# A change to a kernel

A Trainium2 kernel in raw Bass. Each change is traced through the code before it is run; then its result is given, and at the end why.

## The inputs

From the reference program:

~~~python
kernel_name = 'mk_hybrid_d1_jaxref_r8_44caf8'
~~~

The reference program's inputs, by name, type and shape:

~~~text
L0_attn_a_x: float32 [4, 256, 256]
L0_attn_a_wq: float32 [256, 3072]
L0_attn_a_wkv_a: float32 [256, 128]
L0_attn_a_wkv_b: float32 [64, 4096]
L0_attn_a_wo: float32 [2048, 256]
L0_attn_a_kv_norm_w: float32 [64]
L0_attn_b_Wq: float32 [256, 256]
L0_attn_b_Wk: float32 [256, 256]
L0_attn_b_Wv: float32 [256, 256]
L0_attn_b_Wo: float32 [256, 256]
L0_ffn_gate_w: float32 [60, 256]
L0_ffn_shared_gate_w: float32 [1, 256]
L0_ffn_w13: float32 [60, 352, 256]
L0_ffn_w2: float32 [60, 256, 176]
L0_ffn_se_gate_up_w: float32 [1408, 256]
L0_ffn_se_down_w: float32 [256, 704]
~~~

## The kernel

This version passes the check below. Parts that the changes do not touch are left out, as marked.

~~~python
from contextlib import ExitStack
import numpy as np
import concourse.bass as bass
from concourse import mybir
F32 = mybir.dt.float32
BF16 = mybir.dt.bfloat16
I32 = mybir.dt.int32
U32 = mybir.dt.uint32
ALU = mybir.AluOpType
ACT = mybir.ActivationFunctionType
AX = mybir.AxisListType.X
P = 128
# ... lines 13 to 16 left out
HEADS = 16
PAIRS = HEADS // 2
# ... lines 19 to 23 left out
SLOTS = TOP * TOK // P + EXPERTS
SLOT_DEPTH = 4
GATHER_DEPTH = 8
TURNS = SLOTS // SLOT_DEPTH
LN_EPS, RMS_EPS = 1e-5, 1e-6
def build(nc, a, out):
    with ExitStack() as ctx:
# ... lines 31 to 49 left out
        for name, n in (("w_loaded", SLOT_DEPTH), ("x_gathered", SLOT_DEPTH), ("y_stored", SLOT_DEPTH), ("y_gathered", GATHER_DEPTH)):
# ... lines 51 to 53 left out
        with nc.Block() as block:
            @block.sync
            def _(sp):
                sp.dma_start(g["x"][:, :, :], a["x"].rearrange("(n p) d -> p n d", p=P)).then_inc(g["loaded_x"], 16)
                sp.dma_start(g["ident"][:, :], a["ident"]).then_inc(g["loaded_x"], 16)
                sp.dma_start(g["mask"][:, :, :], a["mask"]).then_inc(g["loaded_x"], 16)
                sp.wait_ge(g["loaded_x"], 48)
                for name in LOADS:
                    whole = (slice(None),) * len(a[name].shape)
                    sp.dma_start(g[name][whole], a[name][whole]).then_inc(names[name], 16)
            @block.gpsimd
            def _(pool):
                pool.memset(g["halves"][:, :], -0.5)
        for n, phase in enumerate(PHASES):
            if phase in ("latent", "rotary"):
                attention(nc, g, a, str(n), n, phase == "latent")
# ... lines 70 to 72 left out
        with nc.Block() as block:
            @block.sync
            def _(sp):
                sp.dma_start(out.rearrange("(n p) d -> p n d", p=P), g["x"][:, :, :]).then_inc(stored, 16)
                sp.wait_ge(stored, 16)
PHASES = ["latent", "experts", "rotary", "experts"]
LOADS = ["wq_nopeT", "wkT", "wkv_a", "kv_w", "rope_k", "rope_q", "wq_rope", "wvT", "wo_a", "gate", "se_up", "se_down",
         "count", "w_rot", "rope_b", "wo_b"]
class Norm:
# ... lines 82 to 90 left out
        self.before = before
# ... lines 92 to 111 left out
    def tensor(self, pe, g, banks):
        for m in range(NT // 2):
# ... lines 114 to 118 left out
            last.then_inc(self.sem("turned"), 1)
    def scalar(self, act, g, banks, done):
        for m in range(NT // 2):
            act.wait_ge(self.sem("turned"), self.count("turned", m + 1))
            act.activation(g["xnT"][:, :, m * 256:(m + 1) * 256],
                           banks[m][:, :].rearrange("p (c n) -> p c n", c=DC), ACT.Copy).then_inc(done, 1)
def attention(nc, g, a, tag, before, latent):
    vd = KVR if latent else HD
    KG = 1 if latent else 2
    SCALE = float(NOPE + ROPE) ** -0.5 if latent else float(HD) ** -0.5
    ROT = ROPE if latent else HD
    QUSE = 5 if latent else 3
    TUSE = 4 + PAIRS + (2 if latent else 1) + (0 if latent else 1)
    OC = HEADS * vd // P
    with ExitStack() as ctx:
# ... lines 134 to 156 left out
        if latent:
            wqn = sb("wqn", [P, DC, HEADS * KVR])
            wvo = sb("wvo", [P, PAIRS, D])
# ... lines 160 to 173 left out
        q_read = [sem(f"q_read{i}") for i in range(2)]
        turned = sem("turned")
        t_read = [sem(f"t_read{i}") for i in range(2)]
        q_ready = sem("q_ready")
        kr_ready = sem("kr_ready")
        scored = sem("scored")
        max_done = sem("max_done")
        exp_done = sem("exp_done")
        summed = sem("summed")
        recip = sem("recip")
        o_done = sem("o_done")
        pre_pe = sem("pre_pe")
        pre_act = sem("pre_act")
        pre_dve = sem("pre_dve")
        pre_pool = sem("pre_pool")
        zeroed = sem("zeroed")
        loaded = g["loaded"]
        TB, QB = 2 * TUSE, 2 * QUSE
        WQN_USES = DC * HEADS * KVR // 512
        WVO_USES = PAIRS * D // 512
        def k_slice(b, i, gr):
            if latent:
                return kT[:, bass.ds(b * SEQ, (i + 1) * P)]
            return kT[:, gr, 0:(i + 1) * P]
        def qi(i, n):
# ... lines 199 to 208 stand in the diff
                    pe.wait_ge(g["loaded_x"], 48)
                    pe.wait_ge(loaded["wq_nopeT"], 16)
                    pe.wait_ge(loaded["wkT"], 16)
                    n = 0
                    for c in range(DC):
                        for half in range(2):
                            if n >= 2:
                                pe.wait_ge(pre_act, n - 1)
                            for k in range(8):
                                h = 8 * half + k
                                last = pe.matmul(Q[n % 2][:, k * KVR:(k + 1) * KVR],
                                                 g["wq_nopeT"][:, h, c * P:(c + 1) * P],
                                                 g["wkT"][:, h, :], start=True, stop=True)
                            last.then_inc(pre_pe, 1)
                            n += 1
                    pe.wait_ge(loaded["wvT"], 16)
                    pe.wait_ge(loaded["wo_a"], 16)
                    for m in range(WVO_USES):
                        pe.wait_ge(pre_act, n - 1)
                        for j in range(2):
                            for half in range(2):
                                h = 4 * m + 2 * j + half
# ... lines 231 to 235 left out
                if latent:
                    pe.wait_ge(loaded["wkv_a"], 16)
                    for m in range(2):
                        pe.wait_ge(xnT_done, 2 * m + 2)
                        for t in range(4):
                            for c in range(DC):
                                last = pe.matmul(O[m][:, t * P:(t + 1) * P],
                                                 g["xnT"][:, c, (4 * m + t) * P:(4 * m + t + 1) * P],
                                                 g["wkv_a"][:, c, :], start=(c == 0), stop=(c == DC - 1))
                        last.then_inc(pre_pe, 1)
                    pe.wait_ge(pre_dve, 7)
                    for m in range(2):
                        for t in range(4):
                            last = pe.transpose(T[m][:, t * P:(t + 1) * P], kv[:, 4 * m + t, :], g["ident"][:, :])
                        last.then_inc(pre_pe, 1)
                    pe.wait_ge(pre_act, WQN_USES + WVO_USES + 4)
                    pe.wait_ge(loaded["wq_rope"], 16)
                else:
                    pe.wait_ge(xnT_done, NT // 2)
                    pe.wait_ge(loaded["w_rot"], 16)
                pe.wait_ge(loaded["wo_b" if not latent else "wo_a"], 16)
# ... lines 257 to 282 stand in the diff
                            to = S[n % 2][:, j * 256:j * 256 + w]
                            pe.matmul(to, qT[:, i, h, :], k_slice(b, i, h // 8), start=True, stop=True)
                            last = pe.matmul(S[n % 2][:, j * 256 + i * P:j * 256 + w], g["mask"][:, 0, :],
                                             g["mask"][:, 1, :], start=False, stop=True, skip_group_check=True)
# ... lines 287 to 294 stand in the diff
                                last = pe.transpose(T[u % 2][:, at:at + P], prob[:, n % 2, j, kb * P:(kb + 1) * P],
                                                    g["ident"][:, :])
                        last.then_inc(turned, 1)
# ... lines 298 to 306 stand in the diff
                                at = (j * (i + 1) + kb) * P
                                if latent:
                                    val = kv[:, bass.ds(b * 2 + kb, 1), 0:KVR].rearrange("p a n -> p (a n)")
                                else:
                                    val = v[:, kb, h * HD:(h + 1) * HD]
                                last = pe.matmul(O[p // 4][:, (h % 8) * vd:(h % 8 + 1) * vd],
                                                 probT[:, n % 2, at:at + P], val,
                                                 start=(kb == 0), stop=(kb == i))
                        last.then_inc(summed, 1)
# ... lines 316 to 333 stand in the diff
                                             start=(c == 0), stop=(c == OC - 1))
                        last.then_inc(projected, 1)
                    for i in range(2):
                        pe.wait_ge(staged, b * 2 + i + 1)
                        if latent:
                            project(i, 0, wqn, 0, 512)
                            project(i, 1, g["wq_rope"], 0, 512)
                            project(i, 2, wqn, 512, 512)
                            turn_queries(i, 0)
                            project(i, 3, g["wq_rope"], 512, 512)
                            for gr in range(1, 4):
                                turn_queries(i, gr)
                        else:
# ... lines 347 to 353 stand in the diff
                                                    g["ident"][:, :])
# ... lines 355 to 363 stand in the diff
                            if p < PAIRS:
                                turn_probs(i, p)
                            if p + 2 < PAIRS:
                                scores(i, p + 2)
                            if p > 0:
                                values(i, p - 1)
                        turn_outputs(i)
                        output(i)
            @block.scalar
            def _(act):
                n = 0
                if latent:
                    for c in range(DC):
                        for half in range(2):
                            act.wait_ge(pre_pe, n + 1)
                            act.activation(wqn[:, c, half * 512:(half + 1) * 512], Q[n % 2][:, :],
                                           ACT.Copy).then_inc(pre_act, 1)
                            n += 1
                    for m in range(WVO_USES):
                        act.wait_ge(pre_pe, n + 1)
                        act.activation(wvo[:, 2 * m:2 * m + 2, :],
                                       Q[n % 2][:, :].rearrange("p (j d) -> p j d", j=2),
                                       ACT.Copy).then_inc(pre_act, 1)
                        n += 1
                norm.scalar(act, g, [T[0], T[1], S[0], S[1]], xnT_done)
                if latent:
                    for m in range(2):
                        act.wait_ge(pre_pe, n + 1)
                        act.activation(kvc[:, 4 * m:4 * m + 4, :], O[m][:, :].rearrange("p (t n) -> p t n", t=4),
                                       ACT.Copy).then_inc(pre_act, 1)
                        n += 1
                    for m in range(2):
                        act.wait_ge(pre_pe, n + 1)
                        act.activation(kT[:, m * 512:(m + 1) * 512], T[m][:, :], ACT.Copy).then_inc(pre_act, 1)
                        n += 1
                with act.Fori(0, BATCH) as b:
                    def unrotated(i, half):
                        u = qi(i, 2 * half)
                        act.wait_ge(projected, b * QB + u + 1)
                        act.activation(q[:, i, 8 * half:8 * half + 8, 0:KVR],
                                       Q[u % 2][:, :].rearrange("p (h n) -> p h n", h=8),
# ... lines 405 to 418 stand in the diff
                            last = act.activation(prob[:, n % 2, j, 0:w], S[n % 2][:, j * 256:j * 256 + w], ACT.Exp,
                                                  bias=nmax[:, i, h:h + 1], scale=1.0,
                                                  accum_out=rsum[:, i, h:h + 1])
                        last.then_inc(exp_done, 1)
# ... lines 423 to 429 stand in the diff
                                           ACT.Copy).then_inc(t_read[u % 2], 1)
                    for i in range(2):
                        if latent:
                            unrotated(i, 0)
                            unrotated(i, 1)
                        for gr in range(4):
                            queries(i, gr)
                        for p in range(PAIRS):
                            softmax(i, p)
                        outputs(i)
            @block.gpsimd
            def _(pool):
                if not latent:
                    pool.memset(q[:, :, :, :], 0.0).then_inc(zeroed, 1)
                norm.gpsimd(pool, g)
                if latent:
                    pool.wait_ge(pre_dve, 3)
                    pool.tensor_tensor(rr[:, :], ms2[:, :], g["halves"][:, :], ALU.pow).then_inc(pre_pool, 1)
                for i in range(2):
                    pool.wait_ge(xnT_done, 1)
                    pool.tensor_copy(xs[:, i, :, :], g["xnT"][:, :, i * P:(i + 1) * P]).then_inc(staged, 1)
                pool.wait_ge(xnT_done, NT // 2)
                with pool.Fori(0, BATCH - 1) as b:
                    for i in range(2):
                        pool.wait_ge(projected, b * QB + qi(i, QUSE - 1))
                        pool.tensor_copy(xs[:, i, :, :],
                                         g["xnT"][:, :, bass.ds(b * SEQ + SEQ + i * P, P)]).then_inc(staged, 1)
            @block.vector
            def _(dve):
                norm.vector(dve, g)
                if latent:
                    step = 0
                    def own(ins):
                        nonlocal step
                        ins.then_inc(pre_dve, 1)
                        step += 1
                        dve.wait_ge(pre_dve, step)
                    dve.wait_ge(pre_act, WQN_USES + WVO_USES + 2)
                    own(dve.tensor_tensor(sq[:, :, :], kvc[:, :, 0:KVR], kvc[:, :, 0:KVR], ALU.mult))
                    own(dve.tensor_reduce(ms[:, :], sq[:, :, :], AX, ALU.add))
                    own(dve.tensor_scalar(ms2[:, :], ms[:, :], 1.0 / KVR, RMS_EPS, ALU.mult, ALU.add))
                    dve.wait_ge(pre_pool, 1)
                    dve.wait_ge(loaded["kv_w"], 16)
                    dve.wait_ge(loaded["rope_k"], 16)
                    own(dve.tensor_tensor(sq[:, :, :], kvc[:, :, 0:KVR],
                                          rr[:, :].unsqueeze(2).broadcast_to([P, NT, KVR]), ALU.mult))
                    own(dve.tensor_tensor(kv[:, :, 0:KVR], sq[:, :, :],
                                          g["kv_w"][:, :].unsqueeze(1).broadcast_to([P, NT, KVR]), ALU.mult))
                    raw = kvc[:, :, KVR:P].rearrange("p (b i) n -> p b i n", i=2)
                    r1 = rot1[:, 0, :].rearrange("p (b i n) -> p b i n", b=BATCH, i=2)
                    r2 = rot2[:, 0, :].rearrange("p (b i n) -> p b i n", b=BATCH, i=2)
# ... lines 481 to 486 left out
                                                     sin[:, :, lo:lo + H].broadcast_to([P, BATCH, H]), ALU.mult)
                    own(last)
                    own(dve.tensor_tensor(kv[:, :, KVR:P], rot1[:, 0, :].rearrange("p (t n) -> p t n", t=NT),
                                          rot2[:, 0, :].rearrange("p (t n) -> p t n", t=NT), ALU.add))
                    dve.wait_ge(loaded["rope_q"], 16)
                else:
                    dve.wait_ge(loaded["rope_b"], 16)
                    dve.wait_ge(zeroed, 1)
                with dve.Fori(0, BATCH) as b:
                    def rotate_latent(i, half):
                        u = qi(i, 1 + 2 * half)
                        dve.wait_ge(projected, b * QB + u + 1)
                        src = Q[u % 2][:, :].rearrange("p (h n) -> p h n", h=8)
                        r1 = rot1[:, half, :].rearrange("p (h n) -> p h n", h=8)
                        r2 = rot2[:, half, :].rearrange("p (h n) -> p h n", h=8)
                        cos, sin = (g["rope_q"][:, i, s, :].unsqueeze(1) for s in range(2))
                        H = ROPE // 2
                        dve.tensor_tensor(r1, src, cos.broadcast_to([P, 8, ROPE]), ALU.mult)
                        for lo, hi in ((0, H), (H, 0)):
# ... lines 506 to 512 stand in the diff
                        dve.wait_ge(projected, b * QB + u + 1)
                        src = Q[u % 2][:, :].rearrange("p (s h n) -> p s h n", s=2, h=HEADS)
                        r1 = rot1[:, 0, :].rearrange("p (s h n) -> p s h n", s=2, h=HEADS)
                        r2 = rot2[:, 0, :].rearrange("p (s h n) -> p s h n", s=2, h=HEADS)
                        H = HD // 2
                        for s in range(2):
                            cos, sin = (g["rope_b"][:, i, s, f, :].unsqueeze(1) for f in range(2))
                            dve.tensor_tensor(r1[:, s], src[:, s], cos.broadcast_to([P, HEADS, HD]), ALU.mult)
                            for lo, hi in ((0, H), (H, 0)):
# ... lines 522 to 528 stand in the diff
                            diagonal = bass.AP(q, start, [[2 * HEADS * P, P], [P + HD, 8], [1, HD]])
                            at = slice(half * P, (half + 1) * P)
                            dve.tensor_tensor(diagonal, rot1[:, 0, at].rearrange("p (h n) -> p h n", h=8),
                                              rot2[:, 0, at].rearrange("p (h n) -> p h n", h=8),
                                              ALU.add).then_inc(q_ready, 1)
                    def keys_values(i):
                        u = qi(i, 1)
# ... lines 536 to 542 stand in the diff
                        n = PAIRS * i + p
                        dve.wait_ge(scored, b * 2 * PAIRS + n + 1)
                        dve.tensor_reduce(nmax[:, i, 2 * p:2 * p + 2],
                                          S[n % 2][:, :].rearrange("p (j n) -> p j n", j=2)[:, :, 0:(i + 1) * P],
# ... lines 547 to 561 stand in the diff
                                          ALU.mult).then_inc(o_done, 1)
                    def add(i):
                        u = qi(i, QUSE - 1)
                        dve.wait_ge(projected, b * QB + u + 1)
                        x = g["x"][:, bass.ds(b * 2 + i, 1), :].rearrange("p a d -> p (a d)")
                        dve.tensor_tensor(x, Q[u % 2][:, 0:D], x, ALU.add).then_inc(q_read[u % 2], 1)
                    for i in range(2):
                        if latent:
                            rotate_latent(i, 0)
                            rotate_latent(i, 1)
                        else:
                            rotate_all(i)
                            keys_values(i)
                        maxima(i, 0)
                        maxima(i, 1)
                        for p in range(PAIRS):
                            probs(i, p)
                            if p + 2 < PAIRS:
                                maxima(i, p + 2)
                            if p == 5:
# ... lines 582 to 584 left out
def experts(nc, g, a, tag, before, run):
    with ExitStack() as ctx:
# ... lines 587 to 590 left out
        E, K = EXPERTS, TOP
# ... lines 592 to 603 left out
        with ExitStack() as inner:
# ... lines 605 to 652 left out
            with nc.Block() as block:
                @block.sync
                def _(sp):
                    sp.wait_ge(norm.sem("xn_done"), norm.count("xn_done", NT))
                    sp.dma_start(g["xn_dram"].rearrange("(n p) d -> p n d", p=P), g["xn"][:, :, :]).then_inc(stored, 16)
                    sp.wait_ge(stored, 16)
                @block.gpsimd
                def _(pool):
                    norm.gpsimd(pool, g)
                    for n in range(2 * SHARED_CHUNKS):
                        pool.wait_ge(gu_read, 2 * n + 2)
                        pool.tensor_tensor(hT[:, n // 2, (n % 2) * 512:(n % 2 + 1) * 512], sg[:, n % 2, :],
                                           up[:, n % 2, :], ALU.mult).then_inc(h_done, 1)
                @block.tensor
                def _(pe):
# ... lines 668 to 717 left out
                @block.scalar
                def _(act):
                    norm.scalar(act, g, bank[0:4], xnT_done)
                    act.wait_ge(logits, 1)
                    act.activation(lg[:, :, :], bank[0][:, 0:NT * (E + 1)].rearrange("p (t e) -> p t e", t=NT),
                                   ACT.Copy).then_inc(lg_done, 1)
                    act.wait_ge(chain, 2)
                    act.activation(pr[:, :, :], lgs[:, :, :], ACT.Exp).then_inc(ex_done, 1)
                    act.activation(small[:, 3, :], lg[:, :, E], ACT.Exp, scale=-1.0).then_inc(ex_done, 1)
                    for n in range(2 * SHARED_CHUNKS):
                        act.wait_ge(gu, n + 1)
                        if n >= 2:
                            act.wait_ge(h_done, n - 1)
                        act.activation(sg[:, n % 2, :], bank[4 + 2 * (n % 2)][:, :], ACT.Silu).then_inc(gu_read, 1)
                        act.activation(up[:, n % 2, :], bank[5 + 2 * (n % 2)][:, :], ACT.Copy).then_inc(gu_read, 1)
                @block.vector
                def _(dve):
# ... lines 735 to 789 left out
                    for t in range(NT):
                        at = slice(t * K, (t + 1) * K)
                        if t >= 2:
                            dve.wait_ge(listed, t - 1)
                        dve.tensor_tensor(in_row[:, t % 2, :, :], iota.unsqueeze(1).broadcast_to([P, K, P]),
                                          partf[:, 0, at].unsqueeze(2).broadcast_to([P, K, P]), ALU.is_equal)
                        own(dve.tensor_tensor(in_slot[:, t % 2, 0], iota[:, 0:SLOTS].unsqueeze(1).broadcast_to([P, K, SLOTS]),
                                              partf[:, 1, at].unsqueeze(2).broadcast_to([P, K, SLOTS]), ALU.is_equal))
# ... lines 798 to 810 left out
        with ExitStack() as inner:
# ... lines 812 to 814 left out
            assert TURNS * DEPTH == SLOTS
# ... lines 816 to 826 left out
            y_stored = g["y_stored"]
# ... lines 828 to 840 left out
            with nc.Block() as block:
                @block.sync
                def _(sp):
                    def load(j, s):
                        e = sp.value_load(row[0:1, bass.ds(s, 1)], min_val=0, max_val=EXPERTS - 1)
                        sp.dma_start(w13[:, j, :, :], a["w13"][bass.ds(e, 1)].rearrange("a p c n -> p (a c) n")).then_inc(w_loaded[j], 16)
                        sp.dma_start(w2[:, j, :, :], a["w2"][bass.ds(e, 1)].rearrange("a p c n -> p (a c) n")).then_inc(w_loaded[j], 16)
                    def store(turn, j):
                        s = turn * DEPTH + j
                        sp.wait_ge(y_done, s + 1)
                        sp.dma_start(g["y_dram"][bass.ds(s * P, P), :], y[:, j, :]).then_inc(y_stored[j], 16)
                    for j in range(DEPTH):
                        load(j, j)
                    with sp.Fori(0, TURNS - 1) as turn:
                        for j in range(DEPTH):
                            sp.wait_ge(down_done, turn * DEPTH + j + 1)
                            load(j, turn * DEPTH + DEPTH + j)
                            store(turn, j)
                    for j in range(DEPTH):
                        store(TURNS - 1, j)
                    for j in range(DEPTH):
                        sp.wait_ge(y_stored[j], 16 * TURNS * (run + 1))
                @block.gpsimd
                def _(pool):
                    pool.memset(h[:, :, :], 0.0).then_inc(cleared, 1)
                    def gather(s, j):
                        pool.tensor_copy(who[:, j:j + 1], ids[:, bass.ds(s, 1)]).then_inc(who_ready, 1)
                        pool.wait_ge(who_ready, s + 1)
                        pool.sem_inc(who_seen, 1)
                        pool.indirect_dma_start(xg[:, j, :], None, g["xn_dram"],
                                                bass.IndirectOffsetOnAxis(ap=who[:, j:j + 1], axis=0),
                                                ).then_inc(x_gathered[j], 16)
                    for j in range(DEPTH):
                        gather(j, j)
                    with pool.Fori(0, TURNS - 1) as turn:
                        for j in range(DEPTH):
                            pool.wait_ge(x_turned, turn * DEPTH + j + 1)
                            gather(turn * DEPTH + DEPTH + j, j)
                @block.tensor
                def _(pe):
                    def turn_x(turn, j):
                        s = turn * DEPTH + j
                        pe.wait_ge(x_gathered[j], 16 * (turn + 1 + run * TURNS))
                        if not (isinstance(turn, int) and s < 2):
# ... lines 885 to 889 left out
                    def gate_up(turn, j):
                        s = turn * DEPTH + j
                        pe.wait_ge(w_loaded[j], 32 * (turn + 1 + run * TURNS))
                        pe.wait_ge(xgT_done, s + 1)
                        if not (isinstance(turn, int) and s < 2):
# ... lines 895 to 899 left out
                    def down(turn, j):
                        s = turn * DEPTH + j
                        pe.wait_ge(h_done, s + 1)
                        first = isinstance(turn, int) and s < 2
# ... lines 904 to 918 left out
                            gate_up(turn, j)
                            if j < DEPTH - 1:
                                turn_x(turn, j + 1)
                            elif not final:
                                turn_x(turn + 1, 0)
                            if j > 0:
                                down(turn, j - 1)
                            elif not first:
                                down(turn - 1, DEPTH - 1)
                    turn_x(0, 0)
                    slots(0, first=True)
                    with pe.Fori(1, TURNS - 1) as turn:
                        slots(turn)
                    slots(TURNS - 1, final=True)
                    down(TURNS - 1, DEPTH - 1)
                @block.scalar
                def _(act):
                    def silu(turn, j):
                        act.wait_ge(gu_done, turn * DEPTH + j + 1)
                        act.activation(act_g[:, j % 2, :], G[j % 2][:, 0:INTER], ACT.Silu).then_inc(silu_done, 1)
# ... lines 939 to 945 stand in the diff
                        for j in range(DEPTH):
                            silu(turn, j)
                            if j > 0:
                                weigh(turn, j - 1)
                            elif not first:
                                weigh(turn - 1, DEPTH - 1)
                    slots(0, first=True)
                    with act.Fori(1, TURNS) as turn:
                        slots(turn)
                    weigh(TURNS - 1, DEPTH - 1)
                @block.vector
                def _(dve):
                    dve.wait_ge(cleared, 1)
                    def copy_x(turn, j):
                        dve.wait_ge(x_turned, turn * DEPTH + j + 1)
                        dve.tensor_copy(xgT[:, j % 2, :, :],
                                        TX[j % 2][:, 0:D].rearrange("p (c n) -> p c n", c=DC)).then_inc(xgT_done, 1)
                    def gate(turn, j):
                        s = turn * DEPTH + j
                        dve.wait_ge(silu_done, s + 1)
                        dve.tensor_tensor(h[:, j % 2, 0:INTER], G[j % 2][:, INTER:2 * INTER], act_g[:, j % 2, :],
                                          ALU.mult).then_inc(h_done, 1)
                    def copy_h(turn, j):
                        dve.wait_ge(h_turned, turn * DEPTH + j + 1)
                        dve.tensor_copy(hT[:, j % 2, :, :],
                                        TH[j % 2][0:IC, 0:D].rearrange("p (c n) -> p c n", c=2)).then_inc(hT_done, 1)
                    def slots(turn, first=False, final=False):
                        for j in range(DEPTH):
                            if j < DEPTH - 1:
                                copy_x(turn, j + 1)
                            elif not final:
                                copy_x(turn + 1, 0)
                            if j > 0:
                                copy_h(turn, j - 1)
                            elif not first:
                                copy_h(turn - 1, DEPTH - 1)
                            gate(turn, j)
                    copy_x(0, 0)
                    slots(0, first=True)
                    with dve.Fori(1, TURNS - 1) as turn:
                        slots(turn)
                    slots(TURNS - 1, final=True)
                    copy_h(TURNS - 1, DEPTH - 1)
        with ExitStack() as inner:
# ... lines 990 to 992 left out
            summed = sem("y_summed")
            with nc.Block() as block:
                @block.gpsimd
                def _(pool):
                    for n in range(NT * K):
                        if n >= DEPTH:
                            pool.wait_ge(summed, n - DEPTH + 1)
                        pool.indirect_dma_start(yg[:, n % DEPTH, :], None, g["y_dram"],
                                                bass.IndirectOffsetOnAxis(ap=place[:, n:n + 1].bitcast(U32), axis=0),
                                                ).then_inc(gathered[n % DEPTH], 16)
                @block.vector
                def _(dve):
                    for n in range(NT * K):
                        dve.wait_ge(gathered[n % DEPTH], 16 * (n // DEPTH + 1 + run * NT * K // DEPTH))
                        if n % K:
                            dve.wait_ge(summed, n)
                        dve.tensor_tensor(g["x"][:, n // K, :], g["x"][:, n // K, :], yg[:, n % DEPTH, :],
                                          ALU.add).then_inc(summed, 1)
# ... lines 1011 to 1069 left out
~~~

## The check

Each version is built for the chip and then run in the instruction-level simulator with its race detector on. The run must end, and the outputs must be finite and agree with the reference within bounds. A version can fail by a data race, a semaphore race, a deadlock, NaN or inf, wrong values, a read of memory that it has not written, or a refusal by the build. The simulator fills memory that was never written with NaN and refuses most reads of bytes that still belong to an earlier tile.

## Change 1, to the kernel above

~~~diff
--- before.py
+++ after.py
@@ -199,10 +199,16 @@
             return QUSE * i + n
         def ti(i, n):
             return TUSE * i + n
+        START = 1
+        from_start = [*q_read, *t_read, exp_done, o_done, summed, turned]
         T_Q = 0 if latent else 1
         T_P = T_Q + 4
         T_O = T_P + PAIRS
         with nc.Block() as block:
+            @block.sync
+            def _(sp):
+                for counter in from_start:
+                    sp.sem_inc(counter, START)
             @block.tensor
             def _(pe):
                 if latent:
@@ -257,26 +263,26 @@
                 with pe.Fori(0, BATCH) as b:
                     def project(i, n, w, cols, width):
                         u = qi(i, n)
-                        pe.wait_ge(q_read[u % 2], b * (QB // 2) + u // 2)
+                        pe.wait_ge(q_read[u % 2], START + b * (QB // 2) + u // 2)
                         for c in range(DC):
                             last = pe.matmul(Q[u % 2][:, 0:width], xs[:, i, c, :], w[:, c, cols:cols + width],
                                              start=(c == 0), stop=(c == DC - 1))
                         last.then_inc(projected, 1)
                     def turn_queries(i, gr):
                         u = ti(i, T_Q + gr)
-                        pe.wait_ge(t_read[u % 2], b * (TB // 2) + u // 2)
+                        pe.wait_ge(t_read[u % 2], START + b * (TB // 2) + u // 2)
                         if latent:
                             at = qi(i, 2 * (gr // 2))
-                            pe.wait_ge(q_read[at % 2], b * (QB // 2) + at // 2 + 1)
+                            pe.wait_ge(q_read[at % 2], START + b * (QB // 2) + at // 2 + 1)
                         pe.wait_ge(q_ready, b * 4 + 2 * i + gr // 2 + 1)
                         for k in range(4):
                             last = pe.transpose(T[u % 2][:, k * P:(k + 1) * P], q[:, i, 4 * gr + k, :], g["ident"][:, :])
                         last.then_inc(turned, 1)
                     def scores(i, p):
                         n = PAIRS * i + p
-                        pe.wait_ge(exp_done, b * 2 * PAIRS + max(n - 1, 0))
+                        pe.wait_ge(exp_done, START + b * 2 * PAIRS + max(n - 1, 0))
                         at = ti(i, T_Q + p // 2)
-                        pe.wait_ge(t_read[at % 2], b * (TB // 2) + at // 2 + 1)
+                        pe.wait_ge(t_read[at % 2], START + b * (TB // 2) + at // 2 + 1)
                         w = (i + 1) * P
                         for j in range(2):
                             h = 2 * p + j
@@ -287,8 +293,8 @@
                         last.then_inc(scored, 1)
                     def turn_probs(i, p):
                         n, u = PAIRS * i + p, ti(i, T_P + p)
-                        pe.wait_ge(exp_done, b * 2 * PAIRS + n + 1)
-                        pe.wait_ge(t_read[u % 2], b * (TB // 2) + u // 2)
+                        pe.wait_ge(exp_done, START + b * 2 * PAIRS + n + 1)
+                        pe.wait_ge(t_read[u % 2], START + b * (TB // 2) + u // 2)
                         for j in range(2):
                             for kb in range(i + 1):
                                 at = (j * (i + 1) + kb) * P
@@ -298,9 +304,9 @@
                     def values(i, p):
                         n = PAIRS * i + p
                         at = ti(i, T_P + p)
-                        pe.wait_ge(t_read[at % 2], b * (TB // 2) + at // 2 + 1)
+                        pe.wait_ge(t_read[at % 2], START + b * (TB // 2) + at // 2 + 1)
                         if p % 4 == 0:
-                            pe.wait_ge(o_done, b * 4 + max(2 * i + p // 4 - 1, 0))
+                            pe.wait_ge(o_done, START + b * 4 + max(2 * i + p // 4 - 1, 0))
                         for j in range(2):
                             h = 2 * p + j
                             for kb in range(i + 1):
@@ -316,18 +322,18 @@
                     def turn_outputs(i):
                         for m in range((OC + 3) // 4):
                             u = ti(i, T_O + m)
-                            pe.wait_ge(t_read[u % 2], b * (TB // 2) + u // 2)
-                            pe.wait_ge(o_done, b * 4 + 2 * i + (m + 1 if latent else 2))
+                            pe.wait_ge(t_read[u % 2], START + b * (TB // 2) + u // 2)
+                            pe.wait_ge(o_done, START + b * 4 + 2 * i + (m + 1 if latent else 2))
                             for k in range(min(4, OC)):
                                 last = pe.transpose(T[u % 2][:, k * P:(k + 1) * P],
                                                     o[:, i, (4 * m + k) * P:(4 * m + k + 1) * P], g["ident"][:, :])
                             last.then_inc(turned, 1)
                     def output(i):
                         u = qi(i, QUSE - 1)
-                        pe.wait_ge(q_read[u % 2], b * (QB // 2) + u // 2)
+                        pe.wait_ge(q_read[u % 2], START + b * (QB // 2) + u // 2)
                         for m in range((OC + 3) // 4):
                             at = ti(i, T_O + m)
-                            pe.wait_ge(t_read[at % 2], b * (TB // 2) + at // 2 + 1)
+                            pe.wait_ge(t_read[at % 2], START + b * (TB // 2) + at // 2 + 1)
                         w = wvo if latent else g["wo_b"]
                         for c in range(OC):
                             last = pe.matmul(Q[u % 2][:, 0:D], oT[:, i, c, :], w[:, c, :],
@@ -347,7 +353,7 @@
                             project(i, 0, g["w_rot"], 0, 512)
                             project(i, 1, g["w_rot"], 512, 256)
                             u = ti(i, 0)
-                            pe.wait_ge(t_read[u % 2], b * (TB // 2) + u // 2)
+                            pe.wait_ge(t_read[u % 2], START + b * (TB // 2) + u // 2)
                             pe.wait_ge(kr_ready, b * 2 + i + 1)
                             for k in range(2):
                                 last = pe.transpose(T[u % 2][:, k * P:(k + 1) * P], kr[:, k * P:(k + 1) * P],
@@ -355,9 +361,9 @@
                             last.then_inc(turned, 1)
                             for gr in range(4):
                                 turn_queries(i, gr)
-                            pe.wait_ge(t_read[u % 2], b * (TB // 2) + u // 2 + 1)
+                            pe.wait_ge(t_read[u % 2], START + b * (TB // 2) + u // 2 + 1)
                             at = qi(i, 1)
-                            pe.wait_ge(q_read[at % 2], b * (QB // 2) + at // 2 + 1)
+                            pe.wait_ge(q_read[at % 2], START + b * (QB // 2) + at // 2 + 1)
                         scores(i, 0)
                         scores(i, 1)
                         for p in range(PAIRS + 1):
@@ -405,14 +411,14 @@
                                        ACT.Copy, scale=SCALE).then_inc(q_read[u % 2], 1)
                     def queries(i, gr):
                         u = ti(i, T_Q + gr)
-                        act.wait_ge(turned, b * TB + u + 1)
+                        act.wait_ge(turned, START + b * TB + u + 1)
                         act.activation(qT[:, i, 4 * gr:4 * gr + 4, :],
                                        T[u % 2][:, :].rearrange("p (h n) -> p h n", h=4),
                                        ACT.Copy).then_inc(t_read[u % 2], 1)
                     def softmax(i, p):
                         n = PAIRS * i + p
                         act.wait_ge(max_done, b * 2 * PAIRS + n + 1)
-                        act.wait_ge(turned, b * TB + (ti((n - 2) // PAIRS, T_P + (n - 2) % PAIRS) + 1 if n >= 2 else 0))
+                        act.wait_ge(turned, START + b * TB + (ti((n - 2) // PAIRS, T_P + (n - 2) % PAIRS) + 1 if n >= 2 else 0))
                         w = (i + 1) * P
                         for j in range(2):
                             h = 2 * p + j
@@ -423,7 +429,7 @@
                     def outputs(i):
                         for m in range((OC + 3) // 4):
                             u = ti(i, T_O + m)
-                            act.wait_ge(turned, b * TB + u + 1)
+                            act.wait_ge(turned, START + b * TB + u + 1)
                             k = min(4, OC)
                             act.activation(oT[:, i, 4 * m:4 * m + k, :],
                                            T[u % 2][:, 0:k * P].rearrange("p (c n) -> p c n", c=k),
@@ -506,7 +512,7 @@
                             last = dve.tensor_tensor(r2[:, :, lo:lo + H], src[:, :, hi:hi + H],
                                                      sin[:, :, lo:lo + H].broadcast_to([P, 8, H]), ALU.mult)
                         last.then_inc(q_read[u % 2], 1)
-                        dve.wait_ge(q_read[u % 2], b * (QB // 2) + u // 2 + 1)
+                        dve.wait_ge(q_read[u % 2], START + b * (QB // 2) + u // 2 + 1)
                         dve.tensor_tensor(q[:, i, 8 * half:8 * half + 8, KVR:P], r1, r2, ALU.add).then_inc(q_ready, 1)
                     def rotate_all(i):
                         u = qi(i, 0)
@@ -522,7 +528,7 @@
                                 last = dve.tensor_tensor(r2[:, s, :, lo:lo + H], src[:, s, :, hi:hi + H],
                                                          sin[:, :, lo:lo + H].broadcast_to([P, HEADS, H]), ALU.mult)
                         last.then_inc(q_read[u % 2], 1)
-                        dve.wait_ge(q_read[u % 2], b * (QB // 2) + u // 2 + 1)
+                        dve.wait_ge(q_read[u % 2], START + b * (QB // 2) + u // 2 + 1)
                         dve.tensor_tensor(kr[:, :], rot1[:, 0, D:2 * D], rot2[:, 0, D:2 * D], ALU.add).then_inc(kr_ready, 1)
                         for half in range(2):
                             start = (i * HEADS + 8 * half) * P
@@ -536,7 +542,7 @@
                         dve.wait_ge(projected, b * QB + u + 1)
                         dve.tensor_copy(v[:, i, :], Q[u % 2][:, 0:D]).then_inc(q_read[u % 2], 1)
                         u = ti(i, 0)
-                        dve.wait_ge(turned, b * TB + u + 1)
+                        dve.wait_ge(turned, START + b * TB + u + 1)
                         dve.tensor_copy(kT[:, :, i * P:(i + 1) * P],
                                         T[u % 2][:, 0:2 * P].rearrange("p (k n) -> p k n", k=2)).then_inc(t_read[u % 2], 1)
                     def maxima(i, p):
@@ -547,15 +553,15 @@
                                           AX, ALU.max, negate=True).then_inc(max_done, 1)
                     def probs(i, p):
                         n, u = PAIRS * i + p, ti(i, T_P + p)
-                        dve.wait_ge(turned, b * TB + u + 1)
-                        dve.wait_ge(summed, b * 2 * PAIRS + max(n - 1, 0))
+                        dve.wait_ge(turned, START + b * TB + u + 1)
+                        dve.wait_ge(summed, START + b * 2 * PAIRS + max(n - 1, 0))
                         w = 2 * (i + 1) * P
                         dve.tensor_copy(probT[:, n % 2, 0:w], T[u % 2][:, 0:w]).then_inc(t_read[u % 2], 1)
                     def normalise(i, m):
-                        dve.wait_ge(exp_done, b * 2 * PAIRS + PAIRS * i + 4 * m + 4)
+                        dve.wait_ge(exp_done, START + b * 2 * PAIRS + PAIRS * i + 4 * m + 4)
                         dve.reciprocal(rinv[:, i, 8 * m:8 * m + 8], rsum[:, i, 8 * m:8 * m + 8]).then_inc(recip, 1)
                         dve.wait_ge(recip, b * 4 + 2 * i + m + 1)
-                        dve.wait_ge(summed, b * 2 * PAIRS + PAIRS * i + 4 * m + 4)
+                        dve.wait_ge(summed, START + b * 2 * PAIRS + PAIRS * i + 4 * m + 4)
                         dve.tensor_tensor(o[:, i, m * 8 * vd:(m + 1) * 8 * vd].rearrange("p (h n) -> p h n", h=8),
                                           O[m][:, 0:8 * vd].rearrange("p (h n) -> p h n", h=8),
                                           rinv[:, i, 8 * m:8 * m + 8].unsqueeze(2).broadcast_to([P, 8, vd]),
@@ -939,7 +945,8 @@
                     def weigh(turn, j):
                         s = turn * DEPTH + j
                         act.wait_ge(down_done, s + 1)
-                        act.wait_ge(y_stored[j], 16 * (turn + run * TURNS))
+                        if not (isinstance(turn, int) and turn + run == 0):
+                            act.wait_ge(y_stored[j], 16 * (turn + run * TURNS))
                         act.activation(y[:, j, :], Y[j % 2][:, 0:D], ACT.Copy,
                                        scale=wts[:, bass.ds(s, 1)]).then_inc(y_done, 1)
                     def slots(turn, first=False):
~~~

### Trace

1. The hunks, in order.
 - Setup: adds `START = 1`, the list `from_start = [*q_read, *t_read, exp_done, o_done, summed, turned]`, and a `block.sync` function that runs `sp.sem_inc(counter, START)` once on each.
 - Tensor: waits on `q_read`, `t_read`, `exp_done`, `o_done` gain `START +`.
 - Scalar: waits on `turned` in `queries`, `softmax`, `outputs` gain `START +`.
 - Vector: waits on `q_read`, `turned`, `summed`, `exp_done` gain `START +`.
 - Experts: `weigh` skips the `y_stored[j]` wait when `turn` is an int and `turn + run == 0`.
 - No buffer, bank, shape or address changes.

2. Were all waits on the eight semaphores raised? `q_read`: `project`, `turn_queries`, `output`, the rotary wait after the queries, `rotate_latent`, `rotate_all`: all raised. `t_read`: `turn_queries`, `scores`, `turn_probs`, `values`, `turn_outputs`, `output` and both rotary waits: raised. `exp_done`: `scores`, `turn_probs`, `normalise`. `o_done`: `values`, `turn_outputs`. `summed`: `probs`, `normalise`. `turned`: `queries`, `softmax`, `outputs`, `keys_values`, `probs`. The gpsimd loop's waits use `projected`, which is not in the list. The counts balance.

3. Can the kernel deadlock? The SP function has no wait, so all eight increments always arrive. A wait of START + k then needs k engine increments, as before. The last trip is shifted by the same constant, so it stays reachable. No hang follows.

4. With SP now adding to each counter as well, can an engine's increments replace SP's one? `q_read[0]`: the first increment by ACT follows `projected` from `project(0, 0)`, and PE first passes `pe.wait_ge(q_read[u % 2], START + 0)`, which only SP can meet. `q_read[1]` is the same through u = 1. For both, SP's increment is ordered before any reader's increment. In the latent phase `q_read[0]` is then raised at u = 0, 2 by ACT and u = 4 by DVE; before u = 2 PE waits for 2 and before u = 4 for 3, so these are ordered one by one. This closes.

5. `t_read[0]` and `t_read[1]`: the first writers into T[0] and T[1] wait for START + 0 = 1. The reader increments only after `turned`, which PE raises after that wait. In the rotary phase the key transpose at u = 0 has the same wait, and `turn_queries(0, 0)` at u = 1 waits on `t_read[1]`. Both close.

6. `exp_done`: `scores(0, 0)` waits for 1 + max(-1, 0) = 1. ACT's first increment follows `max_done`, which follows `scored`, which follows that wait. SP's increment is thus ordered first. `scores` at n = 2 waits for 2, needing one ACT increment. This closes.

7. `o_done`: `values(0, 0)` waits for 1 before it raises `summed`; DVE's first `o_done` increment waits for `summed` at 1 + 4 = 5. SP's increment precedes it. `summed`: `probs(0, 0)` waits for 1; PE's first `summed` increment, in `values(0, 0)`, waits on the `t_read` that this `probs` copy raises. Both are ordered by a wait that only SP can meet.

8. `turned`: is there such a wait before PE's first increments? PE raises `turned` and never waits on it. The waiters are ACT and DVE. The first is `act.wait_ge(turned, START + b * TB + u + 1)` in `queries(0, 0)`: b = 0, u = 0, value 2. The `softmax` wait for 1 at n = 0, 1 comes after the four `queries`, so it orders nothing earlier.

9. Latent phase, by hand. `turn_queries(0, 0)` needs `t_read[0]` >= 1, `q_read[0]` >= 2, `q_ready` >= 1, and its last transpose adds 1 to `turned`. `project(0, 3, ...)` then needs `q_read[1]` >= 2. `turn_queries(0, 1)` has u = 1, gr // 2 = 0: `t_read[1]` >= 1, `q_read[0]` >= 2, `q_ready` >= 1, and adds another 1. None of these depends on ACT having run `queries(0, 0)`, because u = 1 uses the other T tile. So PE can raise `turned` twice before ACT's wait is passed.

10. Is SP's increment of `turned` ordered before PE's second one? SP issues q_read[0], q_read[1], t_read[0], t_read[1], exp_done, o_done, summed, turned, with `turned` last. PE has acquired only the `q_read` and `t_read` increments by then, all earlier in SP's stream. Seeing an earlier increment says nothing of a later one; the engines have independent instruction streams that synchronize only through semaphores, per the Trainium skill's page on the architecture. Nothing in `pre_act`, `pre_dve` or `xnT_done` comes from this SP function.

11. So `turned` >= 2 can be met by SP + PE's first, or by PE's first + second with SP's still pending. T[0] would hold its data in either case, since matmuls complete in program order, so values stay right. The wait still does not determine which increments it saw. `queries(0, 1)` waits for 3, and on PE `turn_queries(0, 2)` needs `t_read[0]` >= 2 from `queries(0, 0)`; the ambiguity starts at the first wait.

12. Rotary phase: the key transpose raises `turned` first, then `turn_queries(0, 0)` at u = 1 raises it again under `t_read[1]` >= 1, without any need for `keys_values`. DVE's wait at u = 0 for 2 and ACT's for 3 have the same unordered SP increment. The same fault recurs.

13. `weigh`: at run 0, turn 0 the dropped wait was for 16 * 0 = 0, which holds at once. `weigh(turn - 1, DEPTH - 1)` inside the loop has a runtime `turn`, so it keeps its wait. In the second run turn + run is 1 and the wait stays. Nothing is lost here.

14. Weighing: no data is overwritten early and no wait becomes unreachable. What remains is `turned`, raised by SP and PE with no order between them, whose first wait can be met by two different sets of increments. In practice SP is very early, so only a detector that reasons from order would report it. A semaphore race in the first latent attention is the forecast.

Verdict before the run: it fails with a semaphore race (chance of passing: 20 in 100).

### Result

The version failed with a semaphore race.

~~~text
SemaphoreRace: Activation (I-760) waits for semaphore $148 turned0 >= 2, which can be met by SP (I-98) (incremented it to 1), PE (I-250) (incremented it to 2) and also by PE (I-250) (incremented it to 2), PE (I-260) (incremented it to 3): on hardware the wait may pass after either.
~~~

## Trying a fix

Steps 8 to 11 found it: `turned0 >= 2` at Activation I-760 is met by SP I-98 with PE I-250, or by PE I-250 with I-260. A `turned` wait for `START` before PE's loop must put SP's increment first, for both phases, step 12's rotary waits included.

~~~diff
--- before.py
+++ after.py
@@ -261,4 +261,5 @@
                     pe.wait_ge(loaded["w_rot"], 16)
                 pe.wait_ge(loaded["wo_b" if not latent else "wo_a"], 16)
+                pe.wait_ge(turned, START)
                 with pe.Fori(0, BATCH) as b:
                     def project(i, n, w, cols, width):
~~~

Before its loop PE has raised `turned` zero times, so a wait for 1 can be met by SP alone, and every later PE increment is ordered after it. SP waits for nothing, so the new wait cannot deadlock, and no count changes. The other seven counters have their first wait before any engine increment. The remaining risk is a second semaphore race hidden behind this one, possibly resting on a left-out line, which seems small. Chance of passing: 93 in 100.

The patched version passed the check.

The check confirms the one added wait in the latent and rotary phases alike; the patched version was not run on a chip. It cures the fault and keeps all eight start increments and the `weigh` edit, which no run tested alone. The wait stands before the whole loop, so the first `project` calls also wait for SP's last increment, an order only the `turned` increments need.

## Why change 1 failed

A wait for a count fixes which increments it saw only if any it did not count, and that could stand in for one it counted, are ordered after it or after those it counted. PE's second increment of `turned` was neither, since SP's was not ordered before it. Before the change PE alone raised `turned`, so program order fixed the set. On a chip the early pass needs PE's second increment, and T[0] is already written by then; harm there is not shown, and the chip's fate stays unclear.

The trace in hindsight. The forecast was right. Steps 8 to 11 decided it: `turned` lacked a wait that only SP can meet ahead of its raiser's first increments. PE never waits on `summed` either, but `probs(0, 0)` on DVE orders that one. Step 9 is thin on `project(0, 3, ...)`: its `q_read[1]` >= 2 is raised by DVE in `rotate_latent(0, 0)`, which does not depend on ACT's `queries(0, 0)`, so the conclusion holds. Step 5 is wrong that the first writers into T[0] and T[1] wait on `t_read`: in both phases `norm.tensor` transposes into them before the loop without that wait, and in the latent phase PE transposes into `T[m]` again before the loop, after a wait on `pre_dve`. Those transposes raise the norm's own semaphore and `pre_pe`, so what it concludes of `t_read` holds for the loop. Step 12's rotary case was not seen failing, since the check stopped at `turned0`; the wait in the patched version covers it too. Step 13's reading of `weigh` fits the patched version, which keeps that edit and passes.

To carry over. When a start value is added to a semaphore by a different engine from the one that counts on it, check for each counter that the start value is ordered before any increment that could stand in for it at a wait. A wait that only the start value can meet gives that order, on the counting engine or on one it has waited for; so does a wait on another semaphore that is raised only after the start value has landed.
